# A change to a kernel

A Trainium2 kernel in Tile. Each change is traced through the code before it is run; then its result is given, and at the end why.

## The reference

~~~python
import numpy as np
import jax
import jax.numpy as jnp
def _softmax(x, axis=-1):
    return jax.nn.softmax(x, axis=axis)
def _gelu(x):
    return jax.nn.gelu(x, approximate=True)
def _silu(x):
    return jax.nn.silu(x)
def _sigmoid(x):
    return jax.nn.sigmoid(x)
def _layernorm(x, axis=-1, eps=1e-05):
    m = jnp.mean(x, axis=axis, keepdims=True)
    v = jnp.var(x, axis=axis, keepdims=True)
    return (x - m) / jnp.sqrt(v + eps)
def _scatter_add(tgt, idx, src, axis=0):
    return tgt.at[idx].add(src)
def _segment_sum(src, seg, n):
    return jax.ops.segment_sum(src, seg, n)
kernel_name = 'mk_adaln_d1_jaxref_r8_7e6d00'
def setup_inputs(seed: int=0):
    np.random.seed(seed)
    _w = jnp.asarray
    def _L0_attn_setup():
        import jax, jax.numpy as jnp
        import numpy as np
        B, S, D = (8, 256, 128)
        EPS = 1e-07
        def _loc_weights(steps):
            idx = jnp.arange(steps)
            location = jnp.abs(idx[None, :] - idx[:, None]).astype(jnp.float32)
            lw = 1.0 / (location + EPS) * (location != 0).astype(jnp.float32)
            return lw
        key = jax.random.key(seed)
        kx, kw = jax.random.split(key)
        x = jax.random.normal(kx, (B, S, D), dtype=jnp.float32)
        limit = float(np.sqrt(6.0 / (D + D)))
        W = jax.random.uniform(kw, (D, D), dtype=jnp.float32, minval=-limit, maxval=limit)
        b = jnp.zeros((D,), dtype=jnp.float32)
        return {'x': x, 'W': W, 'b': b}
    _L0_attn_in = _L0_attn_setup()
    def _L0_ffn_setup():
        import jax, jax.numpy as jnp
        import numpy as np
        D_MODEL, D_FF, N_EXPERTS, TOP_K = (128, 512, 8, 2)
        BATCH, SEQ = (2, 256)
        key = jax.random.key(seed)
        ks = jax.random.split(key, 10)
        s = 0.02
        return {'x': jax.random.normal(ks[0], (BATCH, SEQ, D_MODEL), jnp.float32), 'Wg': jax.random.normal(ks[1], (D_MODEL, N_EXPERTS), jnp.float32) * s, 'W1': jax.random.normal(ks[2], (N_EXPERTS, D_MODEL, D_FF), jnp.float32) * s, 'b1': jnp.zeros((N_EXPERTS, D_FF), jnp.float32), 'W2': jax.random.normal(ks[3], (N_EXPERTS, D_FF, D_MODEL), jnp.float32) * s, 'b2': jnp.zeros((N_EXPERTS, D_MODEL), jnp.float32), 'Ws1': jax.random.normal(ks[4], (D_MODEL, D_FF), jnp.float32) * s, 'bs1': jnp.zeros((D_FF,), jnp.float32), 'Ws2': jax.random.normal(ks[5], (D_FF, D_MODEL), jnp.float32) * s, 'bs2': jnp.zeros((D_MODEL,), jnp.float32)}
    _L0_ffn_in = _L0_ffn_setup()
    _L0_c = _w((lambda *s: np.random.randn(*s).astype(np.float32) * 0.05)(8, 128))
    _L0_wmod = _w((lambda *s: np.random.randn(*s).astype(np.float32) * 0.05)(128, 6 * 128) * 128 ** (-0.5))
    _d = {'L0_attn_x': _L0_attn_in['x'], 'L0_attn_W': _L0_attn_in['W'], 'L0_attn_b': _L0_attn_in['b'], 'L0_ffn_Wg': _L0_ffn_in['Wg'], 'L0_ffn_W1': _L0_ffn_in['W1'], 'L0_ffn_b1': _L0_ffn_in['b1'], 'L0_ffn_W2': _L0_ffn_in['W2'], 'L0_ffn_b2': _L0_ffn_in['b2'], 'L0_ffn_Ws1': _L0_ffn_in['Ws1'], 'L0_ffn_bs1': _L0_ffn_in['bs1'], 'L0_ffn_Ws2': _L0_ffn_in['Ws2'], 'L0_ffn_bs2': _L0_ffn_in['bs2'], 'L0_c': _L0_c, 'L0_wmod': _L0_wmod}
    _x0 = _d['L0_attn_x']
    _d['L0_attn_x'] = jax.random.normal(jax.random.fold_in(jax.random.key(seed), 1), (8, 1024, 128), dtype=_x0.dtype)
    del _x0
    return _d
def reference(L0_attn_x, L0_attn_W, L0_attn_b, L0_ffn_Wg, L0_ffn_W1, L0_ffn_b1, L0_ffn_W2, L0_ffn_b2, L0_ffn_Ws1, L0_ffn_bs1, L0_ffn_Ws2, L0_ffn_bs2, L0_c, L0_wmod):
    def _L0_attn_ref(x, W, b):
        import jax, jax.numpy as jnp
        import numpy as np
        B, S, D = (8, 256, 128)
        EPS = 1e-07
        def _loc_weights(steps):
            idx = jnp.arange(steps)
            location = jnp.abs(idx[None, :] - idx[:, None]).astype(jnp.float32)
            lw = 1.0 / (location + EPS) * (location != 0).astype(jnp.float32)
            return lw
        steps = x.shape[1]
        x_tran = jnp.matmul(x, W) + b
        weights = jnp.einsum('bsd,btd->bst', x_tran, x)
        lw = _loc_weights(steps)
        weights = jnp.exp(jnp.tanh(weights * lw))
        off_diag = 1.0 - jnp.eye(steps, dtype=weights.dtype)
        weights = weights * off_diag
        weights = weights / (jnp.sum(weights, axis=-1, keepdims=True) + EPS)
        return jnp.matmul(weights, x)
    def _L0_ffn_ref(x, Wg, W1, b1, W2, b2, Ws1, bs1, Ws2, bs2):
        import jax, jax.numpy as jnp
        import numpy as np
        D_MODEL, D_FF, N_EXPERTS, TOP_K = (128, 512, 8, 2)
        BATCH, SEQ = (2, 256)
        B, S, D = x.shape
        xf = x.reshape(B * S, D)
        T = B * S
        logits = xf @ Wg
        top_vals, top_idx = jax.lax.top_k(logits, TOP_K)
        top_w = jax.nn.softmax(top_vals, axis=-1)
        combine = jnp.zeros((T, N_EXPERTS), x.dtype).at[jnp.arange(T)[:, None], top_idx].add(top_w)
        h = jax.nn.relu(jnp.einsum('td,edf->tef', xf, W1) + b1)
        sparse = jnp.einsum('te,tef,efd->td', combine, h, W2)
        sparse = sparse + combine @ b2
        shared = jax.nn.relu(xf @ Ws1 + bs1) @ Ws2 + bs2
        out = sparse + shared
        return out.reshape(B, S, D)
    x = L0_attn_x
    mod = (_silu(L0_c) @ L0_wmod).reshape(L0_c.shape[0], 6, 1, -1)
    sa, ca, ga, sb, cb, gb = (mod[:, 0], mod[:, 1], mod[:, 2], mod[:, 3], mod[:, 4], mod[:, 5])
    ga = (2 * (ga >= 0) - 1) * jnp.maximum(jnp.abs(ga), 0.25)
    gb = (2 * (gb >= 0) - 1) * jnp.maximum(jnp.abs(gb), 0.25)
    h = _layernorm(x, axis=-1) * (1 + ca) + sa
    x = x + ga * _L0_attn_ref(h, L0_attn_W, L0_attn_b)
    h = _layernorm(x, axis=-1) * (1 + cb) + sb
    x = x + gb * _L0_ffn_ref(h, L0_ffn_Wg, L0_ffn_W1, L0_ffn_b1, L0_ffn_W2, L0_ffn_b2, L0_ffn_Ws1, L0_ffn_bs1, L0_ffn_Ws2, L0_ffn_bs2)
    return x
_drawn_inputs = setup_inputs
def setup_inputs(seed=0):
    import zlib
    import numpy as np
    out = dict(_drawn_inputs(seed))
    spreads = {'L0_attn_b': (0.0, 0.8),
     'L0_ffn_b1': (0.0, 0.8),
     'L0_ffn_b2': (0.0, 0.462),
     'L0_ffn_bs1': (0.0, 0.8),
     'L0_ffn_bs2': (0.0, 0.336)}
    factors = {'L0_attn_W': 8.0,
     'L0_ffn_Wg': 2.872,
     'L0_ffn_W1': 5.207,
     'L0_ffn_W2': 4.073,
     'L0_ffn_Ws1': 3.706,
     'L0_ffn_Ws2': 2.849}
    for name, (base, spread) in spreads.items():
        noise = np.random.default_rng([zlib.crc32(name.encode()), seed]).standard_normal(out[name].shape)
        drawn = base * np.exp(spread * noise) if base else spread * noise
        out[name] = jnp.asarray(drawn.astype(out[name].dtype))
    for name, factor in factors.items():
        out[name] = (out[name] * factor).astype(out[name].dtype)
    return out
~~~

## The kernel

This version passes the check below. Parts that the changes do not touch are left out, as marked.

~~~python
from contextlib import ExitStack
import concourse.bass as bass
import concourse.tile as tile
from concourse import mybir
from concourse.masks import make_identity
from concourse._compat import with_exitstack
F32 = mybir.dt.float32
F32R = mybir.dt.float32r
BF16 = mybir.dt.bfloat16
I32 = mybir.dt.int32
AF = mybir.ActivationFunctionType
ALU = mybir.AluOpType
AX = mybir.AxisListType
PSUM = bass.MemoryType.PSUM
DRAM = bass.MemoryType.DRAM
LN_EPS = 1e-5
ATT_EPS = 1e-7
FLOOR = 0.25
LOWEST = -3.0e38
MAGIC = 0x5F3759DF
NOWHERE = 1 << 20
@with_exitstack
# ... lines 23 to 40 left out
):
    nc = tc.nc
    B, S, D = x.shape
    E, _, DFF = W1.shape
    P = 128
    K = 2
    assert D == P
    NB = S // P
    H = 512
    NH = S // H
    HB = H // P
    FC = DFF // P
    G = 256
    GB = G // P
    NTOK = B * S
    CAP = NTOK + G
    NT = (NTOK * K + E * (G - 1)) // G
    R = D + 2
    NROW = E * CAP + G
    O_B1, O_W2 = 2 * DFF, 2 * DFF + FC
    O_B2 = O_W2 + FC * D
    WR = O_B2 + D
    from collections import deque
    PE, POOL = mybir.EngineType.PE, mybir.EngineType.Pool
    RYB = 4
    const = ctx.enter_context(tc.tile_pool(name="const", bufs=1))
    p1 = ctx.enter_context(tc.tile_pool(name="p1", bufs=1))
    p2 = ctx.enter_context(tc.tile_pool(name="p2", bufs=2))
    p3 = ctx.enter_context(tc.tile_pool(name="p3", bufs=3))
    p4 = ctx.enter_context(tc.tile_pool(name="p4", bufs=4))
    p8 = ctx.enter_context(tc.tile_pool(name="p8", bufs=8))
    pry = ctx.enter_context(tc.tile_pool(name="pry", bufs=RYB))
    small = ctx.enter_context(tc.tile_pool(name="small", bufs=2))
    dram = ctx.enter_context(tc.tile_pool(name="dram", bufs=1, space=DRAM))
    ps_mm = ctx.enter_context(tc.tile_pool(name="ps_mm", bufs=3, space=PSUM))
    ps_av = ctx.enter_context(tc.tile_pool(name="ps_av", bufs=3, space=PSUM))
    ps_tp = ctx.enter_context(tc.tile_pool(name="ps_tp", bufs=2, space=PSUM))
    def bank_mm(name: str):
        return ps_mm.tile([P, H], F32, tag="mm", name=name)
    def bank_av(name: str):
        return ps_av.tile([P, H], F32, tag="av", name=name)
    def bank_tp(name: str):
        return ps_tp.tile([P, H], F32, tag="tp", name=name)
    STEPS = NB + 2
    CAP = NTOK + P
    NROW = E * CAP + P
    WB = WR + DFF
    NF = (K * NTOK - E * (G - 1) + G - 1) // G
    NT = NF + (K * NTOK - NF * G + E * (P - 1)) // P
    PLAN = {0: (0,) * 10, 1: (0, 0, 0, 0, 0, 0, 0, 0, 1, 1), 2: (0, 1, 0, 1, 0, 0, 1, 0, 1, 0), 3: (1, 0, 0, 0, 0, 1, 1, 1, 1, 1)}
    ROUTE = (4, 5, 6, 8), (3, 3, 2)
    R0 = ((5, 6, 7, 9), (0, 8))
    R1 = ROUTE
    R2 = ((6, 7, 8, 10), (8,))
    R3 = ROUTE
    R4 = ROUTE
    R5 = ROUTE
    R6 = ((3, 4, 5, 7), (2, 3, 3))
    R7 = ((4, 5, 6, 7), (3, 3, 2))
    ROUTES = {0: R0, 1: R1, 2: R2, 3: R3, 4: R4, 5: R5, 6: R6, 7: R7}
    ORDER = ((4, 0), (4, 6), (4, 6), (4, 6), (1, 23), (3, 37), (12, 0))
    SOONB = (1,)
    PADS = 1
    AHEAD = 19
    S_XR = 80
    S_WB = 77
    RC = 4
    MC = 8
    W1_STEP = tuple(range(8, 16))
    W2_STEP = 12
    NSH = 4
    N1 = (3, 3, 3, 3, 3, 3, 3)
    LAG = 4
    LAGX = 4
    HP = 0
    N2P = (0,)
    NPRE = 4
    RPRE = 6
    SOON = 400
    SOON2 = 300
    NACT = 4
    rows_d = dram.tile([NROW, R], F32, name="rows_d")
    res_d = dram.tile([NTOK * K, D], F32, name="res_d")
    wblk_d = dram.tile([E * P, WB], F32, name="wblk_d")
    mod_d = dram.tile([B, 6 * D], F32, name="mod_d")
    bsum_d = dram.tile([E, D], F32, name="bsum_d")
    lw1_d = dram.tile([2 * S], F32, name="lw1_d")
    lwx_d = dram.tile([P * 2 * S], F32, name="lwx_d")
    wblk_v = wblk_d.rearrange("(e p) c -> e p c", p=P)
    NV = E * FC + FC + 1
    R_BS1, R_BA = E * FC, E * FC + FC
    x1s = [const.tile([P, NB, D], F32, name=f"x1_{b}") for b in range(B)]
    def load_x(b: int):
        nc.sync.dma_start(x1s[b], x[b].rearrange("(n p) d -> p n d", p=P))
    x_0 = x[0].rearrange("(n p) d -> p n d", p=P)
    nc.sync.dma_start(x1s[0][:, 0:HB, :], x_0[:, 0:HB, :])
    nc.sync.dma_start(x1s[0][:, HB:NB, :], x_0[:, HB:NB, :])
    crow = p4.tile([B, P], F32, tag="sh", name="crow")
    nc.scalar.dma_start(crow, c)
    wmod_sb = p4.tile([P, 6 * D], F32, tag="wt", name="wmod_sb")
    nc.scalar.dma_start(wmod_sb[:, 0 : 2 * D], wmod[:, 0 : 2 * D])
    W_sb = p4.tile([P, D], F32, tag="wt", name="W_sb")
    nc.sync.dma_start(W_sb, W)
    load_x(1)
    nc.sync.dma_start(wmod_sb[:, 2 * D : 6 * D], wmod[:, 2 * D : 6 * D])
    vrows = p4.tile([NV, P], F32, tag="wt", name="vrows")
    nc.sync.dma_start(vrows[R_BA:NV, :], b_attn.rearrange("(o p) -> o p", o=1))
    nc.sync.dma_start(vrows[0:R_BS1, :], b1.rearrange("e (f p) -> (e f) p", p=P))
    nc.sync.dma_start(vrows[R_BS1:R_BA, :], bs1.rearrange("(f p) -> f p", p=P))
    t_f = const.tile([P, 1], F32, name="t_f")
    nc.gpsimd.memset(t_f, 0.0)
    nc.scalar.activation(t_f, t_f, AF.Exp)
    LOFF = S - P
    LN = LOFF + S
    LW = 2 * S
    LC = LW // P
    off_i = p4.tile([P, LC], I32, tag="sh", name="off_i")
    nc.gpsimd.iota(off_i, pattern=[[1, LC]], base=-S, channel_multiplier=LC)
    ident = const.tile([P, P], F32, name="ident")
    make_identity(nc, ident)
    off = p4.tile([P, LC], F32, tag="sh", name="off")
    lw1 = p4.tile([P, LC], F32, tag="sh", name="lw1")
    with tc.high_priority():
        nc.vector.tensor_copy(off, off_i)
        nc.vector.scalar_tensor_tensor(off, off, -1.0, off, op0=ALU.mult, op1=ALU.max)
        nc.vector.tensor_scalar_add(lw1, off, ATT_EPS)
        nc.vector.reciprocal(lw1, lw1)
        lw_ready = nc.vector.scalar_tensor_tensor(
            lw1, off, 0.0, lw1, op0=ALU.not_equal, op1=ALU.mult
        )
    nc.sync.dma_start(lw1_d.rearrange("(p c) -> p c", c=LC), lw1)
    nc.scalar.dma_start(
        lwx_d.rearrange("(p w) -> p w", w=LW), lw1_d.partition_broadcast(P)
    )
    lw = const.tile([P, LN], F32, name="lw")
    lw_read = nc.sync.dma_start(
        lw,
        lwx_d[P : P + P * (LW - 1)].rearrange("(p w) -> p w", w=LW - 1)[:, 0:LN],
    )
    offdiag = const.tile([P, P], F32, name="offdiag")
    nc.gpsimd.memset(offdiag, 1.0)
    nc.gpsimd.affine_select(
        out=offdiag,
        in_=offdiag,
        compare_op=ALU.not_equal,
        fill=0.0,
        base=0,
        pattern=[[-1, P]],
        channel_multiplier=1,
    )
    pc = bank_tp("pc")[:, :B]
    nc.tensor.transpose(pc, crow, ident[:B, :B])
    siluT = const.tile([P, B], F32, name="siluT")
    exp_c = nc.scalar.activation(siluT, pc, AF.Exp, scale=-1.0)
    mod0 = p4.tile([P, 2, D], F32, tag="sh", name="mod0")
    def first_modulation():
        nc.vector.tensor_scalar_add(siluT, siluT, 1.0)
        nc.vector.reciprocal(siluT, siluT)
        nc.vector.tensor_mul(siluT, siluT, pc)
        columns(0)
        sbc = p4.tile([P, P], F32, tag="sh", name="sbc")
        nc.scalar.copy(sbc, siluT[:, 0:1].to_broadcast([P, P]))
        pm0 = bank_tp("pm0")[:, : 2 * D]
        nc.tensor.matmul(pm0, sbc, wmod_sb[:, 0 : 2 * D], start=True, stop=True)
        nc.scalar.copy(mod0[:, 0, :], pm0[:, 0:D])
        nc.scalar.activation(mod0[:, 1, :], pm0[:, D : 2 * D], AF.Identity, bias=1.0)
        mods[0] = mod0
    mcols = const.tile([P, 4, B], F32, name="mcols")
    def columns(j: int):
        pmc = bank_tp(f"pmc_{j}")[:, : 2 * B]
        for i in range(2):
            o = (3 * j // 2 + i) * D
            nc.tensor.matmul(
                pmc[:, i * B : (i + 1) * B],
                wmod_sb[:, o : o + D],
                siluT,
                start=True,
                stop=True,
            )
        nc.scalar.copy(mcols[:, j, :], pmc[:, 0:B])
        nc.scalar.activation(
            mcols[:, j + 1, :], pmc[:, B : 2 * B], AF.Identity, bias=1.0
        )
    def floored(g, sgn):
        nc.vector.tensor_scalar(sgn, g, 0.0, 2.0, op0=ALU.is_ge, op1=ALU.mult)
        nc.vector.tensor_scalar_add(sgn, sgn, -1.0)
        nc.vector.scalar_tensor_tensor(g, g, -1.0, g, op0=ALU.mult, op1=ALU.max)
        nc.vector.scalar_tensor_tensor(g, g, FLOOR, sgn, op0=ALU.max, op1=ALU.mult)
    mods = {}
    def load_mod(b: int):
        t = p3.tile([P, 5, D], F32, tag="mod", name=f"mod_{b}")
        nc.sync.dma_start(
            t.rearrange("p j d -> p (j d)"), mod_d[b, 0 : 5 * D].partition_broadcast(P)
        )
        mods[b] = t
    gb = const.tile([P, B, D], F32, name="gb")
    cols = const.tile([P, NV], F32, name="cols")
    def vectors():
        pcol = bank_tp("pcol")
        nc.tensor.transpose(pcol[:, :NV], vrows, ident[:NV, :NV])
        nc.vector.tensor_copy(cols, pcol[:, :NV])
    def modulations():
        columns(2)
        mrow = p3.tile([B, 6, D], F32, tag="hid", name="mrow")
        for j in range(2):
            pm = bank_tp(f"pm_{j}")
            nc.tensor.matmul(
                pm[:B, : 3 * D],
                siluT,
                wmod_sb[:, 3 * j * D : 3 * (j + 1) * D],
                start=True,
                stop=True,
            )
            nc.vector.tensor_copy(
                mrow[:, 3 * j : 3 * (j + 1), :].rearrange("b j d -> b (j d)"),
                pm[:B, : 3 * D],
            )
        msgn = p4.tile([B, D], F32, tag="sh", name="msgn")
        for j in (1, 4):
            nc.vector.tensor_scalar_add(mrow[:, j, :], mrow[:, j, :], 1.0)
        for j in (2, 5):
            floored(mrow[:, j, :], msgn)
        nc.sync.dma_start(mod_d, mrow.rearrange("b j d -> b (j d)"))
        nc.sync.dma_start(gb, mod_d[:, 5 * D : 6 * D].partition_broadcast(P))
    def soon():
        return tc.high_priority(offset=SOON)
    def split(hi, lo, src, eng=nc.vector):
        (nc.scalar.copy if eng is nc.vector or not HP else eng.tensor_copy)(hi, src)
        eng.tensor_sub(lo, src, hi.bitcast(F32))
    W_hi = const.tile([P, D], F32R, name="W_hi")
    W_lo = const.tile([P, D], F32R, name="W_lo")
    with tc.issue_after(exp_c.ins):
        split(W_hi, W_lo, W_sb, nc.gpsimd)
    def normalize(dst, src, kind: str, name: str, nact: int = NB, then=None):
        st = small.tile([P, NB, nc.vector.BN_STATS_DIM], F32, tag=f"st{kind}", name=f"st_{name}")
        mv = small.tile([P, NB, nc.vector.BN_AGGR_DIM], F32, tag=f"mv{kind}", name=f"mv_{name}")
        for i in range(NB):
            nc.vector.bn_stats(st[:, i, :], src[:, i, :])
            nc.vector.bn_aggr(mv[:, i, :], st[:, i, :])
        if then:
            then()
        v = small.tile([P, NB], F32, tag=f"v{kind}", name=f"v_{name}")
        nc.vector.tensor_scalar_add(v, mv[:, :, 1], LN_EPS)
        y = small.tile([P, NB], F32, tag=f"y{kind}", name=f"y_{name}")
        a = small.tile([P, NB], F32, tag=f"a{kind}", name=f"a_{name}")
        yi, vi = y.bitcast(I32), v.bitcast(I32)
        nc.vector.tensor_scalar(yi, vi, 1, None, op0=ALU.arith_shift_right)
        nc.vector.tensor_scalar(yi, yi, -1, MAGIC, op0=ALU.mult, op1=ALU.add)
        for _ in range(3):
            nc.vector.tensor_mul(a, y, y)
            nc.vector.scalar_tensor_tensor(a, a, -0.5, v, op0=ALU.mult, op1=ALU.mult)
            nc.vector.scalar_tensor_tensor(y, a, 1.5, y, op0=ALU.add, op1=ALU.mult)
        last = nc.vector.scalar_tensor_tensor(
            a, mv[:, :, 0], -1.0, y, op0=ALU.mult, op1=ALU.mult
        )
        for i in range(NB - nact):
            last = nc.vector.tensor_scalar(
                dst[:, i, :],
                src[:, i, :],
                y[:, i : i + 1],
                a[:, i : i + 1],
                op0=ALU.mult,
                op1=ALU.add,
            )
        for i in range(NB - nact, NB):
            nc.scalar.activation(
                dst[:, i, :],
                src[:, i, :],
                AF.Identity,
                bias=a[:, i : i + 1],
                scale=y[:, i : i + 1],
            )
        return last
    def transposed(hi, lo, src, name: str, mod=None):
        n = hi.shape[-1] // P
        for g in range(0, n, HB):
            m = min(HB, n - g)
            pt = bank_tp(f"pt_{name}_{g}")
            for i in range(m):
                nc.tensor.transpose(pt[:, i * P : (i + 1) * P], src(g + i), ident)
            part = slice(g * P, (g + m) * P)
            with soon():
                if mod is None:
                    split(hi[:, part], lo[:, part], pt[:, : m * P])
                    continue
                times, plus = mod
                nc.scalar.activation(
                    hi[:, part], pt[:, : m * P], AF.Identity, bias=plus, scale=times
                )
                full = p4.tile([P, H], F32, tag="sh", name=f"full_{name}_{g}")[:, : m * P]
                nc.vector.tensor_scalar(
                    full, pt[:, : m * P], times, plus, op0=ALU.mult, op1=ALU.add
                )
                nc.vector.tensor_sub(lo[:, part], full, hi[:, part].bitcast(F32))
    def modulated(hd, b: int, j: int, eng, m: int):
        for g in range(0, NB, m):
            hg = hd[:, g : g + m, :]
            mod = mods[b]
            eng.tensor_mul(hg, hg, mod[:, j + 1 : j + 2, :].to_broadcast([P, m, D]))
            eng.tensor_add(hg, hg, mod[:, j : j + 1, :].to_broadcast([P, m, D]))
    def column(j: int, b: int):
        return mcols[:, j + 1, b : b + 1], mcols[:, j, b : b + 1]
    def product3(acc, a_hi, a_lo, b_hi, b_lo):
        nc.tensor.matmul(acc, a_hi, b_hi, start=True, stop=False)
        nc.tensor.matmul(acc, a_hi, b_lo, start=False, stop=False)
        nc.tensor.matmul(acc, a_lo, b_hi, start=False, stop=True)
    hs, hTs, qTs, pavs, wts, openers = {}, {}, {}, {}, {}, {}
    QB = 3
    def norm1(b: int, then=None):
        h = p2.tile([P, NB, D + 1], F32, tag="h", name=f"h_{b}")
        nc.gpsimd.memset(h[:, :, D : D + 1], 1.0)
        hd = h[:, :, 0:D]
        a = normalize(hd, x1s[b], "a", f"a{b}", NB if b else NACT, then)
        hs[b] = h
        if b:
            modulated(hd, b, 0, nc.gpsimd, NB)
        return a.ins
    def turn_h(b: int, g: int):
        h = hs[b]
        if g == 0:
            hTs[b] = p1.tile([P, 2, S], F32R, tag="hT", name=f"hT_{b}")
        hT = hTs[b][:, :, g * H : (g + 1) * H]
        transposed(
            hT[:, 0, :], hT[:, 1, :], lambda i: h[:, g * HB + i, 0:D], f"h{b}_{g}",
            None if b else column(0, b),
        )
    def queries(b: int):
        hT = hTs[b]
        qT = p1.tile([P, 2, S], F32R, tag="qT", name=f"qT_{b}")
        for g in range(NH):
            q = slice(g * H, (g + 1) * H)
            pq = bank_mm(f"pq_{b}_{g}")
            product3(pq, W_hi, W_lo, hT[:, 0, q], hT[:, 1, q])
            ba = cols[:, R_BA : R_BA + 1]
            with soon():
                nc.scalar.activation(qT[:, 0, q], pq, AF.Identity, bias=ba)
                nc.vector.scalar_tensor_tensor(
                    qT[:, 1, q],
                    pq,
                    ba,
                    qT[:, 0, q].bitcast(F32),
                    op0=ALU.add,
                    op1=ALU.subtract,
                )
        qTs[b] = qT
    def scores(b: int, n: int):
        hT, qT = hTs[b], qTs[b]
        wt = p4.tile([P, S], F32, tag="wt", name=f"wt_{b}_{n}")
        keys = slice(n * P, (n + 1) * P)
        for g in range(NH):
            q = slice(g * H, (g + 1) * H)
            psc = bank_mm(f"psc_{b}_{n}_{g}")
            product3(psc, hT[:, 0, keys], hT[:, 1, keys], qT[:, 0, q], qT[:, 1, q])
            l0 = g * H - n * P + LOFF
            with soon():
                nc.vector.tensor_mul(wt[:, q], psc, lw[:, l0 : l0 + H])
        with tc.high_priority(offset=SOON2):
            nc.scalar.activation(wt, wt, AF.Tanh)
            nc.scalar.activation(wt, wt, AF.Exp)
            nc.vector.tensor_mul(wt[:, keys], wt[:, keys], offdiag)
        wts[b, n] = wt
    def attend(b: int, n: int):
# ... lines 403 to 405 left out
        for i in range(NB):
            o = (i % QB) * (D + 1)
            opens = n == 0 and i % QB == 0
            with ExitStack() as after:
                if n == 0 and not opens:
                    after.enter_context(tc.issue_after(openers[b, i // QB]))
                mm = nc.tensor.matmul(
# ... lines 413 to 415 left out
                    start=opens,
                    stop=(n == NB - 1 and i in (QB - 1, 2 * QB - 1, NB - 1)),
                )
            if opens:
                openers[b, i // QB] = mm.ins
    def attended(b: int):
        mod, x1 = mods[b], x1s[b]
        for j, pa in enumerate(pavs.pop(b)):
            m = min(QB, NB - j * QB)
            pv = pa[:, : m * (D + 1)].rearrange("p (i d) -> p i d", d=D + 1)
            den = small.tile([P, QB], F32, tag="den", name=f"den_{b}_{j}")
            nc.vector.tensor_scalar_add(den[:, :m], pv[:, :, D], ATT_EPS)
            nc.vector.reciprocal(den[:, :m], den[:, :m])
            av = p4.tile([P, QB, D], F32, tag="sh", name=f"av_{b}_{j}")
            for i in range(m):
                nc.vector.scalar_tensor_tensor(
                    av[:, i, :],
                    pv[:, i, 0:D],
                    den[:, i : i + 1],
                    mod[:, 2, :],
                    op0=ALU.mult,
                    op1=ALU.mult,
                )
            xp = x1[:, j * QB : j * QB + m, :]
            nc.vector.tensor_add(xp, xp, av[:, :m, :])
    Wgx = const.tile([P, 2, E], F32R, name="Wgx")
    ws1 = const.tile([P, 2, DFF], F32R, name="ws1")
    ws2 = const.tile([P, FC, D], F32, name="ws2")
    rank = const.tile([P, NB, E], F32, name="rank")
    ecap = const.tile([P, NB, E], F32, name="ecap")
    before = const.tile([P, P], BF16, name="before")
    ones = const.tile([P, P], BF16, name="ones")
    cum = const.tile([P, 2, NB + 1, E], BF16, name="cum")
    pad = const.tile([P, R], F32, name="pad")
    first = const.tile([P, E], F32, name="first")
    wrow = const.tile([P, E], F32, name="wrow")
    upto = const.tile([P, E, E], F32, name="upto")
    def row_group(ins):
        tc.add_to_no_dep_group("rows", ins)
    def row_writer(ins):
        tc.declare_no_dep(ins, group="rows", reason="each writes rows of its own")
        row_group(ins)
    def iota_f32(dst, pattern, base, mult, name: str):
        t = p4.tile(list(dst.shape), I32, tag="sh", name=name)
        nc.gpsimd.iota(t, pattern=pattern, base=base, channel_multiplier=mult)
        nc.vector.tensor_copy(dst, t)
    def routing_constants():
        Wg_sb = p4.tile([P, E], F32, tag="sh", name="Wg_sb")
# ... lines 464 to 469 left out
        iota_f32(t_f, [[0, 1]], 0, 1, "t_i")
        nc.gpsimd.memset(upto, 1.0)
        nc.gpsimd.affine_select(
            out=upto,
            in_=upto,
# ... lines 475 to 479 left out
        )
        nc.gpsimd.memset(ones, 1.0)
        nc.gpsimd.affine_select(
            out=before,
            in_=ones,
# ... lines 485 to 489 left out
        )
        nc.gpsimd.memset(cum, 0.0)
        nc.gpsimd.memset(pad, 0.0)
        nc.gpsimd.memset(pad.bitcast(I32)[:, D : D + 1], NOWHERE)
        w = nc.sync.dma_start(rows_d[E * CAP : NROW, :], pad)
        row_writer(w.ins)
    def mixture_constants():
        w1f = p4.tile([P, DFF], F32, tag="sh", name="ws1_f")
        nc.sync.dma_start(w1f, Ws1)
        split(ws1[:, 0, :], ws1[:, 1, :], w1f, nc.gpsimd)
        nc.sync.dma_start(ws2, Ws2.rearrange("(f p) d -> p f d", p=P))
        bsum = p4.tile([E, 2, D], F32, tag="sh", name="bsum")
# ... lines 502 to 509 left out
    def expert_w1(e: int):
        f = p4.tile([P, DFF], F32, tag="sh", name=f"w1f_{e}")
        nc.sync.dma_start(f, W1[e])
        s = p3.tile([P, 2, DFF], F32R, tag="hid", name=f"w1s_{e}")
        split(s[:, 0, :], s[:, 1, :], f, nc.gpsimd)
        nc.sync.dma_start(
            wblk_v[e, :, 0:O_B1], s.rearrange("p j f -> p (j f)").bitcast(F32)
        )
        nc.sync.dma_start(wblk_v[e, :, WR:WB], f)
    def expert_w2(e: int):
        nc.sync.dma_start(
            wblk_v[e, :, O_W2:O_B2].rearrange("p (f d) -> p f d", d=D),
            W2[e].rearrange("(f p) d -> p f d", p=P),
        )
        nc.sync.dma_start(wblk_v[e, :, O_B2:WR], bsum_d[e].partition_broadcast(P))
    def first_of_largest(v, name: str):
        m = small.tile([P, NB], F32, tag=f"m{name[0]}", name=f"m_{name}")
        nc.vector.tensor_reduce(m, v, AX.X, ALU.max)
        oh = small.tile([P, NB, E], F32, tag=f"oh{name[0]}", name=f"oh_{name}")
        nc.vector.tensor_tensor(
            oh, v, m.unsqueeze(2).to_broadcast([P, NB, E]), ALU.is_equal
        )
        nc.vector.tensor_mul(oh, oh, rank)
        r = small.tile([P, NB], F32, tag="r", name=f"r_{name}")
        nc.vector.tensor_reduce(r, oh, AX.X, ALU.max)
        nc.vector.tensor_tensor(
            oh, oh, r.unsqueeze(2).to_broadcast([P, NB, E]), ALU.is_equal
        )
        return m, oh
    h2Ts, sts, lgs, picks, plis = {}, {}, {}, {}, {}
    def stage(b: int):
        st = p2.tile([P, NB, K, R], F32, tag="stage", name=f"stage_{b}")
        nc.gpsimd.iota(
            st.bitcast(I32)[:, :, :, D],
            pattern=[[K * P, NB], [1, K]],
            base=b * S * K,
            channel_multiplier=K,
        )
        sts[b] = st
    def norm2(b: int):
        st = sts[b]
        hd = st[:, :, 0, 0:D]
        normalize(hd, x1s[b], "f", f"f{b}")
        if b not in N2P:
            modulated(hd, b, 3, nc.vector, NB)
            nc.scalar.copy(st[:, :, 1, 0:D], hd)
    def turn_m(b: int):
        st = sts[b]
        pool, tag = (p3, "big") if b < B - 1 else (p1, "hT")
        h2T = pool.tile([P, 2, S], F32R, tag=tag, name=f"h2T_{b}")
        transposed(
            h2T[:, 0, :], h2T[:, 1, :], lambda i: st[:, i, 0, 0:D], f"m{b}",
            column(2, b) if b in N2P else None,
        )
        if b in N2P:
            hd = st[:, :, 0, 0:D]
            modulated(hd, b, 3, nc.gpsimd, HB)
            nc.scalar.copy(st[:, :, 1, 0:D], hd)
        h2Ts[b] = h2T
    def logits(b: int):
# ... lines 570 to 580 left out
        lg = small.tile([P, NB, E], F32, tag="lg", name=f"lg_{b}")
# ... lines 582 to 585 left out
    def pick(b: int):
# ... lines 587 to 590 left out
        ohs = small.tile([P, NB, E], BF16, tag="ohs", name=f"ohs_{b}")
# ... lines 592 to 604 left out
    def place(b: int):
# ... lines 606 to 614 left out
        pl = small.tile([P, NB, E], F32, tag="pl", name=f"pl_{b}")
        nc.vector.tensor_add(pl, ppl.rearrange("p (n e) -> p n e", e=E), ecap)
        plf = small.tile([P, NB, K], F32, tag="plf", name=f"plf_{b}")
        pk = small.tile([P, NB, E], F32, tag="pk", name=f"pk_{b}")
# ... lines 619 to 621 left out
        pli = small.tile([P, NB, K], I32, tag="pli", name=f"pli_{b}")
        nc.vector.tensor_copy(pli, plf)
        plis[b] = pli
    def scatter(b: int, blocks):
        st, pli = sts[b], plis[b]
        for i in blocks:
            for k in range(K):
                s = nc.gpsimd.indirect_dma_start(
                    out=rows_d,
                    out_offset=bass.IndirectOffsetOnAxis(ap=pli[:, i, k : k + 1], axis=0),
# ... lines 632 to 638 left out
    def full_tiles(b: int):
        return max(0, -((E * (G - 1) - K * S * (b + 1)) // G))
    tabs, started = {}, {}
    known = []
    def expose():
        for t in range(len(tabs), len(known)):
            tabs[t] = known[t]
    def table(b: int, n: int):
# ... lines 647 to 649 left out
        cnt = small.tile([P, E], F32, tag="t_cnt", name=f"t_cnt_{b}")
# ... lines 651 to 653 left out
        new = small.tile([P, E], F32, tag="t_new", name=f"t_new_{b}")
# ... lines 655 to 661 left out
    def last_table(cnt, done):
        b = B - 1
        ends = small.tile([P, E], I32, tag="t_ends", name="t_ends")
        nc.vector.tensor_add(ends, cnt, ecap[:, 0, :])
        pads.extend((ends, e) for e in range(E))
        rest = small.tile([P, E], F32, tag="t_rest", name="t_rest")
# ... lines 668 to 670 left out
        head = small.tile([P, E], F32, tag="t_head", name="t_head")
        tp = small.tile([P, 1], F32, tag="t_tp", name="t_tp")
# ... lines 673 to 695 left out
    def assign(name: str, cnt, done, more: int, g: int, head, n: int, b: int):
        def vec(tag: str, dt=F32, w: int = E):
            return small.tile([P, w], dt, tag=f"t_{tag}", name=f"t_{tag}_{name}")
# ... lines 699 to 707 left out
        ee = small.tile([P, E, E], F32, tag="t_ee", name=f"t_ee_{name}")
        nc.vector.tensor_mul(ee, upto, left.unsqueeze(1).to_broadcast([P, E, E]))
        end = vec("end")
        nc.vector.tensor_reduce(end, ee, AX.X, ALU.add)
# ... lines 712 to 718 left out
        if done is None:
            nc.vector.tensor_scalar_mul(row, beg, -1.0)
        else:
            nc.vector.tensor_sub(row, done, beg)
        nc.vector.scalar_tensor_tensor(
# ... lines 724 to 737 left out
    XR = [(p8, "xr")] * 8
    WBS = [(p3, "wb")] * 3
    MORE = [(p2, "h"), (p3, "mod")]
    XR_END = MORE + XR[:6] + MORE + XR[6:]
    WB_END = [(p1, "qT")] + WBS
    at_end, now = {}, [0]
    def buffer(what: str, usual, end, step: int):
        if now[0] < step:
            return usual[0]
        at_end[what] = at_end.get(what, -1) + 1
        return end[at_end[what] % len(end)]
    def fetch_rows(t: int):
        tt, i, b = tabs[t]
        m = GB if t < NF else 1
        _, (r, e) = nc.values_load_multi_w_load_instructions(
            tt[i : i + 1, 0:2],
# ... lines 754 to 765 left out
        xr = pool.tile([P, m, R], F32, tag=tag, name=f"xr_{t}")
# ... lines 767 to 774 left out
        if t < NF:
            tc.declare_no_dep(w.ins, group="pads", reason="a full tile has no padding")
        xrs[t] = xr
    def fetch_weights(t: int):
        r = wrows.pop(t)
        pool, tag = buffer("weights", WBS, WB_END, S_WB)
        wb = pool.tile([P, WR], F32R, tag=tag, name=f"wb_{t}")
        wf = wb.bitcast(F32)
        if t < NF:
            nc.sync.dma_start(wf, wblk_d[bass.ds(r, P), 0:WR])
        else:
            nc.sync.dma_start(wf[:, 0 : WB - O_B1], wblk_d[bass.ds(r, P), O_B1:WB])
        wbs[t] = wb
    def turn(t: int):
        xr = xrs[t]
        if t < NF:
            hT = p4.tile([P, 2, G], F32R, tag="rhT", name=f"rhT_{t}")
            transposed(hT[:, 0, :], hT[:, 1, :], lambda i: xr[:, i, 0:D], f"r{t}")
        else:
            hT = p4.tile([P, P], F32, tag="rhT", name=f"rhT_{t}")
            pt = bank_tp(f"pt_r{t}")[:, :P]
            nc.tensor.transpose(pt, xr[:, 0, 0:D], ident)
            with soon():
                nc.scalar.copy(hT, pt)
        rhTs[t] = hT
    def up(name: str, w, hT_hi, hT_lo, bias):
        hid = p3.tile([P, FC, G], F32, tag="hid", name=f"hid_{name}")
        for f in range(0, FC, 2):
            pu = bank_mm(f"pu_{name}_{f}").rearrange("p (k g) -> p k g", k=2)
            for k in range(2):
                fs = slice((f + k) * P, (f + k + 1) * P)
                product3(pu[:, k, :], w[:, 0, fs], w[:, 1, fs], hT_hi, hT_lo)
            with soon():
                for k in range(2):
                    nc.scalar.activation(
# ... lines 810 to 812 left out
    def up_short(t: int, w, hT, bias):
        hid = p3.tile([P, FC, P], F32, tag="hid", name=f"hid_{t}")
        pu = bank_mm(f"pu_r{t}")
        for f in range(FC):
            fs = slice(f * P, (f + 1) * P)
            nc.tensor.matmul(pu[:, fs], w[:, fs], hT, start=True, stop=True)
        with soon():
            for f in range(FC):
                src, dst = pu[:, f * P : (f + 1) * P], hid[:, f, :]
                if f < NSH:
                    nc.scalar.activation(dst, src, AF.Relu, bias=bias(f))
                else:
                    nc.vector.tensor_scalar(
                        dst, src, bias(f), 0.0, op0=ALU.add, op1=ALU.max
                    )
        return hid
    def down(acc, hid, w):
        for i in range(hid.shape[-1] // P):
            o = slice(i * P, (i + 1) * P)
            for f in range(FC):
                nc.tensor.matmul(
                    acc[:, o],
                    hid[:, f, o],
                    w[:, f, :],
                    start=(f == 0),
                    stop=(f == FC - 1),
                )
# ... lines 840 to 854 left out
    def down_routed(t: int):
        xr, hid, wf = xrs.pop(t), hids.pop(t), wbs.pop(t).bitcast(F32)
        m = GB if t < NF else 1
        pd = bank_tp(f"pd_r{t}")[:, : m * D]
        if t >= NF:
# ... lines 860 to 862 left out
        y = pry.tile([P, m, D], F32, tag="ry", name=f"ry_{t}")
        nc.vector.tensor_add(
            y,
            pd.rearrange("p (i d) -> p i d", d=D),
            wf[:, o + DFF : o + DFF + D].unsqueeze(1).to_broadcast([P, m, D]),
        )
        nc.vector.tensor_mul(
            y, y, xr[:, :, D + 1 : D + 2].to_broadcast([P, m, D])
        )
        for i in range(m):
            s = nc.gpsimd.indirect_dma_start(
                out=res_d,
                out_offset=bass.IndirectOffsetOnAxis(
# ... lines 876 to 884 left out
    def up_shared(b: int, r: int):
        h2T = h2Ts[b]
        q = slice(r * G, (r + 1) * G)
        hids[b, r] = up(
            f"s{b}_{r}",
            ws1,
            h2T[:, 0, q],
            h2T[:, 1, q],
            lambda f: cols[:, R_BS1 + f : R_BS1 + f + 1],
        )
    def down_shared(b: int, r: int):
        pd = bank_tp(f"pd_s{b}_{r}")[:, :G]
        down(pd, hids.pop((b, r)), ws2)
        t = pry.tile([P, GB, D], F32, tag="ry", name=f"sh_{b}_{r}")
        with soon():
            nc.vector.tensor_mul(
                t,
                pd.rearrange("p (i d) -> p i d", d=D),
                gb[:, b : b + 1, :].to_broadcast([P, GB, D]),
            )
        xp = x1s[b][:, r * GB : (r + 1) * GB, :]
        nc.vector.tensor_add(xp, xp, t)
# ... lines 907 to 914 left out
    def ahead(what: str, upto: int, do, ready):
        while at[what] < min(upto, len(units)):
            u = units[at[what]]
            if isinstance(u, int):
                if not ready(u):
                    break
                do(u)
            at[what] += 1
    def fetch():
        i = at["up"]
        at["call"] += 1
        ahead("rows", i + RPRE, fetch_rows, lambda t: t in tabs)
        ahead("weights", i + NPRE, fetch_weights, lambda t: t in tabs)
        for t in xrs:
            called.setdefault(t, at["call"])
    def half_up():
        i = at["up"]
        fetch()
        ahead("turn", i + 3, turn, lambda t: t in xrs and called[t] + lag[0] <= at["call"])
        ahead("turn", i + 1, turn, lambda t: True)
        if i < len(units):
            u = units[i]
            up_routed(u) if isinstance(u, int) else up_shared(*u)
            at["up"] += 1
    def half_down():
        if at["down"] < at["up"] - (at["up"] < len(units)):
            u = units[at["down"]]
            down_routed(u) if isinstance(u, int) else down_shared(*u)
            at["down"] += 1
    def fill(n: int):
        for _ in range(n):
            half_up()
            half_down()
    RES = [(p4, "wt")] * 4 + [(p3, "wb")] * 3 + [(p2, "stage")] * 2 + [(p2, "h")] * 2
    RES += [(p1, "qT"), (p3, "big")]
    PAIRS = {B - 2: "rhT", B - 1: "sh"}
    taken = []
    def results(b: int, i: int, n: int):
        pool, tag = RES[len(taken) % len(RES)] if n == HB else (p4, PAIRS[b])
        taken.append(b)
        y = pool.tile([P, n, K, D], F32, tag=tag, name=f"res_{b}_{i}")
        t0 = b * S + i * P
        nc.sync.dma_start(
            y.rearrange("p n k d -> p n (k d)"),
            res_d[t0 * K : (t0 + n * P) * K, :].rearrange(
                "(n p k) d -> p n (k d)", p=P, k=K
            ),
        )
        u = y[:, :, 0, :]
        nc.gpsimd.tensor_add(u, u, y[:, :, 1, :])
        nc.vector.tensor_mul(u, u, gb[:, b : b + 1, :].to_broadcast([P, n, D]))
        return u
    def store(b: int, i: int, n: int, u):
        nc.vector.tensor_add(u, u, x1s[b][:, i : i + n, :])
        nc.sync.dma_start(
            out[b, i * P : (i + n) * P, :].rearrange("(n p) d -> p n d", p=P), u
        )
    tasks, placed = {}, []
    def at_step(i: int, what, *args):
        tasks.setdefault(i, []).append((what, *args))
    for b in range(B):
        (m, l, p, c), sends = ROUTES.get(b, ROUTE)
        i = (b + 1) * STEPS
        at_step(i + m, turn_m, b)
        at_step(i + l, logits, b)
        at_step(i + p, pick, b)
        at_step(i + c, place, b)
        k = 0
        for j, n in enumerate(sends):
            if n:
                at_step(i + c + j, scatter, b, range(k, k + n))
            k += n
        assert k == NB
        last = i + c + len(sends)
        at_step(last, expose)
    for e in range(E):
        at_step(W1_STEP[e], expert_w1, e)
        at_step(W2_STEP + e, expert_w2, e)
    at_step(RC, routing_constants)
    at_step(MC, mixture_constants)
    with tc.manual_schedule(engines={PE, POOL}):
        with tc.high_priority(), tc.issue_after(lw_ready.ins):
            h_0 = norm1(0, first_modulation)
        ctx.enter_context(tc.issue_after(h_0))
        ctx.enter_context(tc.issue_after(lw_read.ins))
        vectors()
        turn_h(0, 0)
        turn_h(0, 1)
        modulated(hs[0][:, :, 0:D], 0, 0, nc.gpsimd, HB)
        queries(0)
        modulations()
        load_mod(0)
        for step in range(last + 1):
            b, n = step // STEPS, step % STEPS
            now[0] = step
            lag[0] = LAG if b < B else LAGX
            if n == 0 and b + 1 < B:
                if b:
                    load_x(b + 1)
                load_mod(b + 1)
            if n == 0 and 0 < b <= B:
                with soon() if b in SOONB else ExitStack():
                    attended(b - 1)
            if n < NB and b < B:
                scores(b, n)
            if n == NB and b + 1 < B:
                turn_h(b + 1, 0)
            if n == NB + 1 and b + 1 < B:
                queries(b + 1)
            if n >= 2 and b < B:
                attend(b, n - 2)
            if n == NB and b + 1 < B:
                turn_h(b + 1, 1)
            due = tasks.pop(step, [])
            if n == 0 and 0 < b <= B:
                with soon() if b in SOONB else ExitStack():
                    norm2(b - 1)
            if placed:
                k = placed.pop()
                if k:
                    table(k, full_tiles(k) - len(known))
            for what, *args in due:
                if what == expose:
                    what(*args)
            if b + 1 < B and n == N1[b]:
                norm1(b + 1)
            if n == 7 and b < B:
                stage(b)
            write_pads(PADS)
            fetch()
            fill(PLAN.get(b, (1,) * STEPS)[n])
            for what, *args in due:
                if what != expose:
                    what(*args)
                if what == place:
                    placed.append(*args)
        lag[0] = 2
        parts = [(b, i, HB) for b in range(B - 1) for i in range(0, NB, HB)][:-1]
        parts += [(B - 2, i, GB) for i in range(HB, NB, GB)]
        parts += [(B - 1, i, GB) for i in range(0, NB, GB)]
        parts = deque(parts)
        ready = deque()
        while at["down"] < len(units):
            write_pads(PADS)
            u = units[at["down"]]
            tail = at["down"] > units.index(NT - 1)
            if tail:
                for _ in range(1 if taken else AHEAD):
                    if parts:
                        p = parts.popleft()
                        ready.append((*p, results(*p)))
            fill(1)
            if tail:
                while ready and (ready[0][0], ready[0][1] + ready[0][2]) <= (
                    u[0],
                    (u[1] + 1) * GB,
                ):
                    store(*ready.popleft())
_INS = [
    "L0_attn_x",
    "L0_attn_W",
    "L0_attn_b",
    "L0_ffn_Wg",
    "L0_ffn_W1",
    "L0_ffn_b1",
    "L0_ffn_W2",
    "L0_ffn_b2",
# ... lines 1082 to 1088 left out
_OUTS = [((8, 1024, 128), "float32")]
def kernel(**inputs):
# ... lines 1091 to 1097 left out
    for name in _INS:
        a = _np.ascontiguousarray(inputs[name])
        arrays[f"in_{name}_dram"] = a
        args.append(nc.dram_tensor(f"in_{name}_dram", a.shape, _mybir.dt.from_np(a.dtype), kind="ExternalInput").ap())
    for i, (shape, dtype) in enumerate(_OUTS):
        dt = _mybir.dt.from_np(_np.dtype(dtype))
        args.append(nc.dram_tensor(f"out_{i}_dram", shape, dt, kind="ExternalOutput").ap())
    with _tile.TileContext(nc) as tc:
        kernel_body(tc, *args)
    r = _run(nc, [arrays], core_ids=[0])
# ... lines 1108 to 1110 left out
~~~

## The check

Each version is built for the chip and then run in the instruction-level simulator with its race detector on. The run must end, and the outputs must be finite and agree with the reference within bounds. A version can fail by a data race, a semaphore race, a deadlock, NaN or inf, wrong values, a read of memory that it has not written, or a refusal by the build. The simulator fills memory that was never written with NaN and refuses most reads of bytes that still belong to an earlier tile. Tile gives a tile its slot at its first write; tiles of one tag take their slots in the order in which the code first writes them, while other ready work may be reordered; a deadlock over slots is found when the kernel is built.

## Change 1, to the kernel above

~~~diff
--- before.py
+++ after.py
@@ -113,12 +113,14 @@
     LAG = 4
     LAGX = 4
     HP = 0
-    N2P = (0,)
+    N2P = ()
     NPRE = 4
     RPRE = 6
     SOON = 400
     SOON2 = 300
-    NACT = 4
+    NACT = 3
+    NMOD = 3
+    LOP = 1
     rows_d = dram.tile([NROW, R], F32, name="rows_d")
     res_d = dram.tile([NTOK * K, D], F32, name="res_d")
     wblk_d = dram.tile([E * P, WB], F32, name="wblk_d")
@@ -168,7 +170,8 @@
         lw_ready = nc.vector.scalar_tensor_tensor(
             lw1, off, 0.0, lw1, op0=ALU.not_equal, op1=ALU.mult
         )
-    nc.sync.dma_start(lw1_d.rearrange("(p c) -> p c", c=LC), lw1)
+    with tc.high_priority():
+        nc.sync.dma_start(lw1_d.rearrange("(p c) -> p c", c=LC), lw1)
     nc.scalar.dma_start(
         lwx_d.rearrange("(p w) -> p w", w=LW), lw1_d.partition_broadcast(P)
     )
@@ -198,8 +201,9 @@
         nc.vector.reciprocal(siluT, siluT)
         nc.vector.tensor_mul(siluT, siluT, pc)
         columns(0)
+    def first_rows():
         sbc = p4.tile([P, P], F32, tag="sh", name="sbc")
-        nc.scalar.copy(sbc, siluT[:, 0:1].to_broadcast([P, P]))
+        nc.gpsimd.tensor_copy(sbc, siluT[:, 0:1].to_broadcast([P, P]))
         pm0 = bank_tp("pm0")[:, : 2 * D]
         nc.tensor.matmul(pm0, sbc, wmod_sb[:, 0 : 2 * D], start=True, stop=True)
         nc.scalar.copy(mod0[:, 0, :], pm0[:, 0:D])
@@ -331,7 +335,7 @@
                 nc.vector.tensor_scalar(
                     full, pt[:, : m * P], times, plus, op0=ALU.mult, op1=ALU.add
                 )
-                nc.vector.tensor_sub(lo[:, part], full, hi[:, part].bitcast(F32))
+                (nc.gpsimd if name[-1:] == "1" and LOP else nc.vector).tensor_sub(lo[:, part], full, hi[:, part].bitcast(F32))
     def modulated(hd, b: int, j: int, eng, m: int):
         for g in range(0, NB, m):
             hg = hd[:, g : g + m, :]
@@ -1000,15 +1004,14 @@
         vectors()
         turn_h(0, 0)
         turn_h(0, 1)
+        queries(0)
+        first_rows()
         modulated(hs[0][:, :, 0:D], 0, 0, nc.gpsimd, HB)
-        queries(0)
-        modulations()
-        load_mod(0)
         for step in range(last + 1):
             b, n = step // STEPS, step % STEPS
             now[0] = step
             lag[0] = LAG if b < B else LAGX
-            if n == 0 and b + 1 < B:
+            if n == NMOD and b + 1 < B:
                 if b:
                     load_x(b + 1)
                 load_mod(b + 1)
@@ -1017,6 +1020,9 @@
                     attended(b - 1)
             if n < NB and b < B:
                 scores(b, n)
+            if step == 2:
+                modulations()
+                load_mod(0)
             if n == NB and b + 1 < B:
                 turn_h(b + 1, 0)
             if n == NB + 1 and b + 1 < B:
~~~

### Trace

1. Hunks in order.
 - Constants: `N2P = ()`, `NACT = 3`, new `NMOD = 3`, `LOP = 1`. The first turns off the column path of `turn_m(0)`; the second moves one 128-column block of `norm1(0)` from ScalarE to VectorE.
 - The DMA of `lw1` into `lw1_d` is put under `tc.high_priority()`.
 - `first_modulation` is split: a new `first_rows` holds `sbc`, `pm0` and `mod0`, with `sbc` now copied by GpSimd. Tags "sh" and "tp".
 - In `transposed`, the `lo` subtraction goes to GpSimd when the name ends in "1".
 - Prologue: `queries(0)` and `first_rows()` now precede `modulated`; `modulations()` and `load_mod(0)` leave it.
 - `load_x`/`load_mod` of b+1 move from n == 0 to n == 3.
 - `modulations()` and `load_mod(0)` come back at `step == 2`, after `scores`. Tags "hid", "sh", "tp", "mod"; `wmod_sb` (tag "wt") lives longer.

2. Names. `NMOD` and `LOP` are defined in the body before use. `first_rows` sets `mods[0] = mod0`, and the call stands directly before `modulated(hs[0]..., 0, 0, ...)`, which reads rows 0 and 1 of that two-row tile. Nothing between `norm1(0)` and that point reads `mods[0]`: `turn_h(0, g)` takes `column(0, 0)`, from `mcols`, still written by `columns(0)` in `first_modulation`, and `norm1(0)` skips `modulated` because b is 0.

3. Does anything read rows 2 to 4 of `mods[0]` while it is still `mod0`? `attended(0)` reads `mod[:, 2, :]` at step 10, and `norm2(0)` reads rows 3 and 4 at step 10. `load_mod(0)` rebinds it at step 2. Closed.

4. `load_mod(1)` runs at step 3, `load_mod(b + 1)` at 10b+3. `mod_d` is written in `modulations()` at step 2, so the source is written first in code order and the DRAM tile carries the dependency. `norm1(b + 1)` is also at n == 3 (`N1` is all 3), but further down the same step, so `x1s[b+1]` and `mods[b+1]` are written before being read. Last trip: b = 6, step 63, loads batch 7; b = 7 is excluded by `b + 1 < B`. Tag "mod" has three slots: at 10b+3 the live ones are b and b+1, since b-1 ended with `norm2(b-1)` at 10b. `MORE` takes "mod" only from step 80, after the eight mod tiles, in both versions.

5. `N2P = ()`. `norm2(0)` now does `modulated(hd, 0, 3, nc.vector, NB)` and the copy into k = 1, and `turn_m(0)` passes `None`, going through `split`: the path batches 1 to 7 already use. `columns(2)` still writes `mcols[:, 2:4]`, merely unread. `lg`, `pick` and `scatter` see the same modulated values up to rounding. The omitted bodies do not change in the diff.

6. GpSimd subtraction. Names reaching this line have `mod` set: only `h0_0` and `h0_1`, so only the second half goes to GpSimd. Operands: `full` (SBUF, "sh"), `hi` bitcast (SBUF `hT`), `lo` (SBUF `hT`, F32R). No PSUM, which the Trainium skill says GpSimd cannot reach. An F32R output from a GpSimd subtraction already occurs in `split(W_hi, W_lo, W_sb, nc.gpsimd)`. The `sbc` copy reads `siluT`, an SBUF tile, broadcast by step 0, a form `modulated` also feeds to GpSimd. Legal.

7. Cycle between in-order PE and POOL? POOL: memset of h, `lo` subtraction, `sbc` copy, `modulated`. PE: `pmc_0`, `pcol`, eight transposes, `queries(0)`, `pm0`, scores. `queries(0)` waits for `lo` (POOL item 2), which waits for the transposes, earlier on PE. `pm0` waits for `sbc` (POOL item 3), and `modulated` waits for `mod0`, hence `pm0`. Every edge points to something earlier on the other queue. No cycle.

8. Tag "sh", four slots, first writes: crow, off_i, off, lw1, full_0, full_1, sbc, mod0, msgn. full_0 needs crow gone (transposed into `pc` already); full_1 needs off_i; sbc needs off; mod0 needs lw1, released by its DMA, which waits on nothing later. msgn follows full_0. Tag "tp", two banks: pc, pmc_0, pcol, pt_0, pt_1, pm0, pmc_2, pm_0, pm_1, each two behind a tile whose readers are already supplied. `pc` is last read by the `siluT` multiply, before `columns(0)`. Closed.

9. Tag "wt", four slots: does holding `wmod_sb` until step 2 block? First writes: wmod_sb, W_sb, vrows, wt_0_0, wt_0_1, wt_0_2, wt_0_3. W_sb ends with the `W_lo` split and vrows with the `pcol` transpose, both before scores. So wt_0_0 takes the fourth slot, wt_0_1 and wt_0_2 those of W_sb and vrows. At step 2 the four holders are wmod_sb, wt_0_0, wt_0_1, wt_0_2: exactly full. `modulations()` on PE comes right after `scores(0, 2)`, its last `pm_1` matmul frees wmod_sb, and wt_0_3 is written only at step 3. `attend(0, 0)` at step 2 frees wt_0_0 for wt_0_4.

10. That count rests on slots coming from whichever is free. Strict rotation would make wt_0_1 wait for wmod_sb, and `psc_0_2_1`, the third-bank overflow of "mm", would stop PE ahead of `modulations()`. The allocator takes slots from a free pool, so W_sb's slot serves; the suspicion closes.

11. Step 2 on PE: `pmc_2`, `pm_0`, `pm_1` need `siluT`, `wmod_sb` and tp banks, whose readers are ScalarE and VectorE copies with no wait on later PE work. `attend(0, 0)` then needs `modulated` and the exponentials, both sourced earlier. `mrow` in "hid" precedes `expert_w1` (step 8 on). `gb` is read from `down_shared` and later only, after step 2.

12. WAR on h: `modulated` overwrites `h` in place; the transposes of `turn_h(0, *)` read it earlier in code and the tile history orders them. `queries(0)` reads only `hT`, so the swap is harmless. `NACT = 3` gives blocks 0 to 4 to VectorE and 5 to 7 to ScalarE, all eight covered; `h_0` remains a VectorE instruction.

13. The `lw1` DMA change alters priority alone; `lwx_d` still reads `lw1_d` through tracked tiles.

14. Weighing: no fault followed to an end. The riskiest new access is `wmod_sb` read in `modulations()` at step 2 with "wt" exactly full; it closes because `if step == 2:` stands before `scores(0, 3)`, the first write needing that slot. The forecast is a pass, the remaining doubt being a deadlock over slots.

Verdict before the run: it passes the check (chance of passing: 88 in 100).

### Result

The version passed the check.

## Why change 1 passed

A near version produced NaN or inf:

~~~text
NonfiniteError: mod_d_93 has 81920 nan elements, 100%
~~~

From that version to this one:

~~~diff
--- before.py
+++ after.py
@@ -119,6 +119,6 @@
     SOON = 400
     SOON2 = 300
-    NACT = 4
-    NMOD = 2
+    NACT = 3
+    NMOD = 3
     LOP = 1
     rows_d = dram.tile([NROW, R], F32, name="rows_d")
~~~

The place that could most easily have broken is the order of `modulations()` and the loads of the rows it stores. `modulations()` moved from the prologue into `if step == 2:`, and `load_mod` reads `mod_d` in DRAM. Tile tracks dependencies in code order, so a load written above the store has no producer to wait for. In the loop body the `load_mod(b + 1)` block stands above `scores` and above `if step == 2:`. With `NMOD = 3` that block's first call, `load_mod(1)`, falls in step 3, after `nc.sync.dma_start(mod_d, ...)` has been written in step 2.

The near version had `NMOD = 2`. There `load_mod(1)` comes in step 2 but ahead of `modulations()`, so it reads a `mod_d` that nothing has written, which the simulator fills with NaN. The message fits: a `load_mod` transfer covers 128 × 5 × 128 = 81920 elements, all NaN. That the transfer is `mod_1`'s is likely; the message gives only `mod_d_93`. Its other difference, `NACT`, only shares out the normalization blocks of batch 0 and touches no `mod_d` bytes.

The kernel before the change was protected because `modulations()` and `load_mod(0)` preceded the loop. The deciding rule comes from the code's order, the tracking of dependencies in Tile and the stated NaN fill.

On a chip. No chip run of this version is shown, and a pass in the simulator leaves that open.

The trace in hindsight. The forecast was right. Step 4 decided it: it sets the write of `mod_d` at step 2 against the first `load_mod(1)` at step 3, which is the exact order the near version broke. Step 14 ranked the full "wt" slots as the riskiest access; the near run shows that one step less in `NMOD` breaks the `mod_d` order, so that was the narrower margin. The doubt of step 10, whether `wt_0_1` must wait for the slot of `wmod_sb`, is settled: the build found no deadlock. No verdict step guessed at left-out lines; step 5 noted that the omitted bodies do not change.

To carry over. When the block that stores a DRAM table moves into a loop under one step number, and its loads run under another, compare both numbers and the order of the two blocks within the same step: the first load must come after the store in code order.
